# First attention layer: row-max tiles shifted four slots later across the step boundary, with matching moves of the transposes, mask columns and SP load order

A Trainium2 kernel in raw Bass, reviewed for correctness before it was run.

## The reference

~~~python
import numpy as np
import jax
import jax.numpy as jnp
def _softmax(x, axis=-1):
    return jax.nn.softmax(x, axis=axis)
def _gelu(x):
    return jax.nn.gelu(x, approximate=True)
def _silu(x):
    return jax.nn.silu(x)
def _sigmoid(x):
    return jax.nn.sigmoid(x)
def _layernorm(x, axis=-1, eps=1e-05):
    m = jnp.mean(x, axis=axis, keepdims=True)
    v = jnp.var(x, axis=axis, keepdims=True)
    return (x - m) / jnp.sqrt(v + eps)
def _scatter_add(tgt, idx, src, axis=0):
    return tgt.at[idx].add(src)
def _segment_sum(src, seg, n):
    return jax.ops.segment_sum(src, seg, n)
kernel_name = 'mk_cond_resid_d4_seqx_r4_d019be'
def setup_inputs(seed: int=0):
    np.random.seed(seed)
    _w = jnp.asarray
    def _rec_inputs():
        import jax
        import jax.numpy as jnp
        _rk = jax.random.key(seed)
        x = 7.22e-05 + 1 * jax.random.normal(jax.random.fold_in(_rk, 1), (16, 256, 512), jnp.float32)
        _lenS = 256 - jax.random.randint(jax.random.fold_in(_rk, 7), (16,), 0, max(1, 256 // 4) + 1, jnp.int32)
        _lenS2 = 256 - jax.random.randint(jax.random.fold_in(_rk, 8), (16,), 0, max(1, 256 // 4) + 1, jnp.int32)
        cond_2048 = jax.random.bernoulli(jax.random.fold_in(_rk, 11), 0.5063, (16, 512)).astype(jnp.float32)
        return (x, cond_2048)
    x, cond_2048 = _rec_inputs()
    def _L0_cond_setup():
        import jax, jax.numpy as jnp
        import numpy as np
        NH = 8
        NEG = -1e+30
        key = jax.random.key(seed)
        k1, k2, k3, k4 = jax.random.split(key, 4)
        B, D, T = (4, 256, 512)
        x = jax.random.normal(k1, (B, D, T), dtype=jnp.float32)
        mask = jax.random.randint(k2, (B, T), 0, 2).astype(jnp.float32)
        lim = float(np.sqrt(6.0 / (D + D)))
        Wq = jax.random.uniform(k3, (D, D), dtype=jnp.float32, minval=-lim, maxval=lim)
        Wo = jax.random.uniform(k4, (D, D), dtype=jnp.float32, minval=-lim, maxval=lim)
        return {'x': x, 'mask': mask, 'Wq': Wq, 'Wo': Wo}
    _L0_cond_all = _L0_cond_setup()
    _L0_cond_in = {k: v for k, v in _L0_cond_all.items() if k in ('Wq', 'Wo')}
    del _L0_cond_all
    def _L1_cond_setup():
        import jax, jax.numpy as jnp
        import numpy as np
        key = jax.random.key(seed)
        k1, k2 = jax.random.split(key)
        B, T, C, K = (4, 1024, 512, 4)
        x = jax.random.normal(k1, (B, T, C), dtype=jnp.float32)
        w = jax.random.normal(k2, (K, 1, C), dtype=jnp.float32) * 0.1
        return {'x': x, 'w': w}
    _L1_cond_all = _L1_cond_setup()
    _L1_cond_in = {k: v for k, v in _L1_cond_all.items() if k in ()}
    del _L1_cond_all
    def _L2_cond_setup():
        import jax, jax.numpy as jnp
        import numpy as np
        B, T, D = (16, 128, 512)
        key = jax.random.key(seed)
        k0, k1, k2, k3 = jax.random.split(key, 4)
        scale = 1.0 / np.sqrt(D)
        return {'initial_state': jax.random.normal(k0, (B, D), jnp.float32), 'inputs': jax.random.normal(k1, (B, T, D), jnp.float32), 'W_ih': jax.random.normal(k2, (D, 3 * D), jnp.float32) * scale, 'W_hh': jax.random.normal(k3, (D, 3 * D), jnp.float32) * scale, 'b_ih': jnp.zeros((3 * D,), jnp.float32), 'b_hh': jnp.zeros((3 * D,), jnp.float32)}
    _L2_cond_all = _L2_cond_setup()
    _L2_cond_in = {k: v for k, v in _L2_cond_all.items() if k in ('W_ih', 'W_hh', 'b_ih', 'b_hh')}
    del _L2_cond_all
    def _L3_cond_setup():
        import jax, jax.numpy as jnp
        import numpy as np
        import math
        D_MODEL = 256
        NUM_HEAD = 16
        NEG_INF = -1e+30
        key = jax.random.key(seed)
        k_x, k_m, k_q, k_k, k_v = jax.random.split(key, 5)
        B, C, T = (4, D_MODEL, 512)
        x = jax.random.normal(k_x, (B, C, T), dtype=jnp.float32)
        mask = (jax.random.uniform(k_m, (B, T)) < 0.9).astype(jnp.float32)
        limit = math.sqrt(6.0 / (C + C))
        Wq = jax.random.uniform(k_q, (C, C), minval=-limit, maxval=limit, dtype=jnp.float32)
        Wk = jax.random.uniform(k_k, (C, C), minval=-limit, maxval=limit, dtype=jnp.float32)
        Wv = jax.random.uniform(k_v, (C, C), minval=-limit, maxval=limit, dtype=jnp.float32)
        b = jnp.zeros((1,), dtype=jnp.float32)
        return {'x': x, 'mask': mask, 'Wq': Wq, 'Wk': Wk, 'Wv': Wv, 'b': b}
    _L3_cond_all = _L3_cond_setup()
    _L3_cond_in = {k: v for k, v in _L3_cond_all.items() if k in ('Wq', 'Wk', 'Wv', 'b')}
    del _L3_cond_all
    return {'x': x, 'cond_2048': cond_2048, 'L0_cond_Wq': _L0_cond_in['Wq'], 'L0_cond_Wo': _L0_cond_in['Wo'], 'L2_cond_W_ih': _L2_cond_in['W_ih'], 'L2_cond_W_hh': _L2_cond_in['W_hh'], 'L2_cond_b_ih': _L2_cond_in['b_ih'], 'L2_cond_b_hh': _L2_cond_in['b_hh'], 'L3_cond_Wq': _L3_cond_in['Wq'], 'L3_cond_Wk': _L3_cond_in['Wk'], 'L3_cond_Wv': _L3_cond_in['Wv'], 'L3_cond_b': _L3_cond_in['b']}
def reference(x, cond_2048, L0_cond_Wq, L0_cond_Wo, L2_cond_W_ih, L2_cond_W_hh, L2_cond_b_ih, L2_cond_b_hh, L3_cond_Wq, L3_cond_Wk, L3_cond_Wv, L3_cond_b):
    import jax
    import jax.numpy as jnp
    def _L0_cond_ref(x, mask, Wq, Wo):
        import jax, jax.numpy as jnp
        import numpy as np
        NH = 8
        NEG = -1e+30
        B, D, T = x.shape
        dk = D // NH
        scale = 1.0 / jnp.sqrt(jnp.asarray(dk, x.dtype))
        xt = jnp.transpose(x, (0, 2, 1))
        q = xt @ Wq.T
        qh = q.reshape(B, T, NH, dk).transpose(0, 2, 1, 3)
        scores = scale * jnp.einsum('bhqd,bhkd->bhqk', qh, qh)
        cmask = mask[:, None, None, :]
        rmask = mask[:, None, :, None]
        logits = (scores * cmask + (1.0 - cmask) * NEG) * rmask
        attn = jax.nn.softmax(logits, axis=-1)
        ctx = jnp.einsum('bhqk,bhkd->bhqd', attn, qh)
        ctx = ctx.transpose(0, 2, 1, 3).reshape(B, T, D)
        out = ctx @ Wo.T
        return jnp.transpose(out, (0, 2, 1))
    def _L1_cond_ref(x, w):
        import jax, jax.numpy as jnp
        import numpy as np
        K = w.shape[0]
        C = x.shape[-1]
        y = jax.lax.conv_general_dilated(x, w, window_strides=(1,), padding=[(K - 1, 0)], dimension_numbers=('NHC', 'HIO', 'NHC'), feature_group_count=C)
        return y
    def _L2_cond_ref(initial_state, inputs, W_ih, W_hh, b_ih, b_hh):
        import jax, jax.numpy as jnp
        import numpy as np
        B, T, D = (16, 128, 512)
        def cell(h, x):
            gi = x @ W_ih + b_ih
            gh = h @ W_hh + b_hh
            i_r, i_z, i_n = jnp.split(gi, 3, axis=-1)
            h_r, h_z, h_n = jnp.split(gh, 3, axis=-1)
            r = jax.nn.sigmoid(i_r + h_r)
            z = jax.nn.sigmoid(i_z + h_z)
            n = jnp.tanh(i_n + r * h_n)
            h_new = (1.0 - z) * n + z * h
            return (h_new, h_new)
        xs = jnp.swapaxes(inputs, 0, 1)
        _, hs = jax.lax.scan(cell, initial_state, xs)
        return jnp.swapaxes(hs, 0, 1)
    def _L3_cond_ref(x, mask, Wq, Wk, Wv, b):
        import jax, jax.numpy as jnp
        import numpy as np
        import math
        D_MODEL = 256
        NUM_HEAD = 16
        NEG_INF = -1e+30
        B, C, T = x.shape
        H = NUM_HEAD
        Dh = C // H
        def proj(W):
            y = jnp.einsum('oc,bct->bto', W, x)
            return y.reshape(B, T, H, Dh).transpose(0, 2, 1, 3)
        Q, K, V = (proj(Wq), proj(Wk), proj(Wv))
        att = jnp.einsum('bhqd,bhkd->bhqk', Q, K) * (1.0 / math.sqrt(Dh))
        att = att + b[0]
        m = mask[:, None, None, :]
        att = att * m + (1.0 - m) * NEG_INF
        att = jax.nn.softmax(att, axis=-1)
        y = jnp.einsum('bhqk,bhkd->bhqd', att, V)
        y = y.transpose(0, 2, 1, 3).reshape(B, T, C)
        return y.transpose(0, 2, 1)
    x = x + _L0_cond_ref(x, cond_2048, L0_cond_Wq, L0_cond_Wo)
    x = x + _L1_cond_ref(x, cond_2048[:, None, :])
    x = x + _L2_cond_ref(cond_2048, x, L2_cond_W_ih, L2_cond_W_hh, L2_cond_b_ih, L2_cond_b_hh)
    x = x + _L3_cond_ref(x, cond_2048, L3_cond_Wq, L3_cond_Wk, L3_cond_Wv, L3_cond_b)
    return x
_drawn_inputs = setup_inputs
def setup_inputs(seed=0):
    import zlib
    import numpy as np
    out = dict(_drawn_inputs(seed))
    spreads = {'L2_cond_b_ih': (0.0, 0.1), 'L2_cond_b_hh': (0.0, 0.289)}
    factors = {}
    for name, (base, spread) in spreads.items():
        noise = np.random.default_rng([zlib.crc32(name.encode()), seed]).standard_normal(out[name].shape)
        drawn = base * np.exp(spread * noise) if base else spread * noise
        out[name] = jnp.asarray(drawn.astype(out[name].dtype))
    for name, factor in factors.items():
        out[name] = (out[name] * factor).astype(out[name].dtype)
    return out
~~~

## The kernel before

This version passed the check below.

Parts that the change does not touch are left out, as marked.

~~~python
from contextlib import ExitStack
import math
import concourse.bass as bass
from concourse import mybir
F32 = mybir.dt.float32
BF16 = mybir.dt.bfloat16
F16 = mybir.dt.float16
ACT = mybir.ActivationFunctionType
ALU = mybir.AluOpType
AX_X = mybir.AxisListType.X
P = 128
B, C, T = 16, 256, 512
CC, TC = C // P, T // P
TAPS = 16
PAD = TAPS - 1
GATES = 3
NEG = -1e20
H0, D0 = 8, 32
H3, D3 = 16, 16
QW = 32
GH = 4
LAST = B - 1
REGION = 2 * 4 * H0 * T
CW = 32
CHUNKS = C // CW
UNIT = 2.0 ** 11
# ... lines 27 to 44 left out
class Ring:
    def __init__(self, tasks, taken, banks, place=None):
        self.tasks, self.taken, self.banks = tasks, taken, banks
        self.place = place or [n % len(banks) for n in range(len(tasks))]
    def bank(self, n):
        return self.banks[self.place[n]]
    def bank_of(self, kind, idx=0):
        return self.bank(next(i for i, t in enumerate(self.tasks) if t[1] == kind and t[2] == idx))
    def at(self, slot):
        return [(n, t) for n, t in enumerate(self.tasks) if t[0] == slot]
    def free(self, eng, s, n):
# ... lines 56 to 87 left out
def setup_part(nc, g):
    with ExitStack() as ctx:
        sb = lambda name, shape, dt: ctx.enter_context(nc.sbuf_tensor(name, shape, dt))
        sem = lambda name: ctx.enter_context(nc.semaphore(name))
# ... lines 92 to 109 left out
        def _(sp):
# ... lines 111 to 113 left out
            sp.wait_ge(rows_ready, 1)
            sp.dma_start(g.rows[0], rows_sb[:, :]).then_inc(rows_stored, 16)
            sp.wait_ge(bias_ready, 1)
            for slot, (rows, gate) in enumerate(((bias_sum, 0), (bias_f[0], 2), (bias_f[1], 2), (bias_sum, 1))):
                sp.dma_start(g.bias_dram[slot:slot + 1, :], rows[gate:gate + 1, :]).then_inc(bias_stored, 16)
            sp.wait_ge(unit_set, 1)
            sp.dma_start(g.unit, unit_sb[:, :]).then_inc(unit_stored, 16)
# ... lines 121 to 142 left out
            count = [0]
            def link(ins):
                count[0] += 1
                ins.then_inc(chain, 1)
                dve.wait_ge(chain, count[0])
            link(dve.tensor_scalar(inv_sb[:, :], cond_sb[:, :], -1.0, 1.0, ALU.mult, ALU.add))
            link(dve.tensor_scalar(rows_sb[:, :], inv_sb[:, :], NEG * math.sqrt(D0), None, ALU.mult))
            dve.wait_ge(condT_ready, 1)
            dve.tensor_copy(g.condT[:, :, :].rearrange("p k b -> p (k b)"), g.bank[0][:, 0:TC * TAPS])\
               .then_inc(rows_ready, 1)
            dve.wait_ge(bias_loaded, 32)
            dve.tensor_tensor(bias_sum[:, :], bias_f[0][:, :], bias_f[1][:, :], ALU.add).then_inc(bias_ready, 1)
def l0_part(nc, g):
    scale = 1.0 / math.sqrt(D0)
    SLOTS = 16
    AT = {"mtb": 1, "q1": 3, "v1": 5, "mta": 10, "q0": 11, "v0": 13, "out": 15, "reciprocal": 7, "sums": 10}
    SCALE = (11, 13)
    SEGS = 8
    NPART = 4
    with ExitStack() as ctx:
        sb = lambda name, shape, dt: ctx.enter_context(nc.sbuf_tensor(name, shape, dt))
        sem = lambda name: ctx.enter_context(nc.semaphore("l0_" + name))
        probs = sb("l0_probs", [P, 8, 2, T], F32)
        spare = Arena(g.region[:, 4 * TC * TC * GATES * P:])
        xin = spare.take([P, CC, T], F32)
        xres = sb("l0_xres", [P, CC, T], F32)
        mask_bc = Arena(g.region[:, REGION - 2 * T:]).take([P, T], F32)
        qu = spare.take([P, T], F32)
        kq = sb("l0_kq", [P, 2, CC, T], F32)
        v_sb = sb("l0_v", [P, 2, TC, C], F32)
        wq = sb("l0_wq", [P, CC, C], F32)
        wo = sb("l0_wo", [P, CC, C], F32)
        maxes = sb("l0_maxes", [P, 2, TC, GH], F32)
        rest = sb("l0_max_rest", [P, TC, GH], F32)
        spread = sb("l0_max_spread", [P, 2, TC, GH, QW], BF16)
# ... lines 178 to 189 left out
        rows_set, ones_ready, spread_set, ident_set = sem("rows_set"), sem("ones_ready"), sem("spread_set"), sem("ident_set")
        pad_set = sem("pad_set")
        x_loaded, xres_loaded, mask_loaded, keys_loaded = (
            sem("x_loaded"), sem("xres_loaded"), sem("mask_loaded"), sem("keys_loaded"))
        den_stored, den_read, rden_stored, rden_loaded = (
            sem("den_stored"), sem("den_read"), sem("rden_stored"), sem("rden_loaded"))
        kinds = ("st", "max", "q0", "q1", "v0", "v1", "mta", "mtb", "out")
        ready = {k: sem(k + "_ready") for k in kinds}
        taken = {k: sem(k + "_taken") for k in kinds}
        kq_done = [sem("kq0_done"), sem("kq1_done")]
        o_done, d_done, added = sem("o_done"), sem("d_done"), sem("added")
        split_chain, split_done, masks_set = sem("split_chain"), sem("split_done"), [sem("masks_lo_set"), sem("masks_hi_set")]
        o_taken, d_taken = sem("o_taken"), sem("d_taken")
        recip_done, ctx_ready = sem("recip_done"), sem("ctx_ready")
        conv_done = sem("conv_done")
        order = []
        for slot in range(SLOTS):
            order += [(slot, "st", slot, 0, 16), (slot, "max", slot, 1, 16)]
            for kind, off in (("mtb", 0), ("q1", 1), ("v1", 1), ("mta", 1), ("q0", 2), ("v0", 2), ("out", -1)):
                if AT[kind] == slot:
                    order.append((slot, kind, 0, off, 1))
        assert len(order) % len(pairs) == 0
        tasks = Ring(order, taken, pairs)
        block = ctx.enter_context(nc.Block())
        def max_tile(slot):
            return slot // 8, slot % 8 // 2, 1 - slot % 2
        @block.sync
        def _(sp):
            def load_x(b):
                sp.dma_start(xin[:, :, :], g.x[bass.ds(b, 1)].rearrange("o (c p) t -> p (o c) t", c=CC)).then_inc(x_loaded, 16)
            def load_mask(b):
                sp.dma_start(mask_bc[:, :], g.cond[bass.ds(b, 1), :].broadcast_to([P, T])).then_inc(mask_loaded, 16)
            def load_keys(b, par):
                sp.dma_start(key_rows[3:P:QW, par, :], g.rows[0, bass.ds(b, 1), :].broadcast_to([GH, T])).then_inc(keys_loaded, 16)
            def store_den(grp, count):
                wait(sp, d_taken, count)
                sp.dma_start(g.den_dram[GH * grp:GH * grp + GH, :], den_sb[0:P:QW, :]).then_inc(den_stored, 16)
            def load_rden(grp, count):
                wait(sp, ctx_ready, count)
                for j in range(GH):
                    sp.dma_start(rden_bc[QW * j:QW * j + QW, :],
                                 g.rden_dram[GH * grp + j:GH * grp + j + 1, :].broadcast_to([QW, T]))\
                      .then_inc(rden_loaded, 16)
            load_x(0)
            for n, w in enumerate((g.l0_wq, g.l0_wo)):
                sp.dma_start(w_raw[:, n, :].rearrange("p (m c) -> p m c", m=CC),
                             w.rearrange("(m p) c -> p m c", m=CC)).then_inc(w_loaded, 16)
            load_mask(0)
            sp.wait_ge(rows_set, 1)
            load_keys(0, 0)
            PAIRS = [(1, -1), (1, 0), (1, 1), (1, 2), (2, -2), (2, -1), (2, 0), (2, 1), (16, 0), (32, 0), (128, -128)]
            def step(s, par):
                if isinstance(s, int) and s > LAST:
                    wait(sp, ready["out"], s - 1)
                    sp.dma_start(xres[:, :, :], g.x[s - 1:s].rearrange("o (c p) t -> p (o c) t", c=CC)).then_inc(xres_loaded, 16)
                    return
                n = Counts(sp, s, PAIRS)
                if active(s, -1):
                    store_den(1, n(2, 0))
                    wait(sp, den_stored, n(32, 0))
                    sp.dma_start(den_c[:, :], g.den_dram[0:H0, :].rearrange("h (a n) -> (h a) n", n=H0 * T // P))\
                      .then_inc(den_read, 16)
                    wait(sp, recip_done, n(1, 0))
                    wait(sp, rden_loaded, n(128, -128))
                    sp.dma_start(g.rden_dram[0:H0, :].rearrange("h (a n) -> (h a) n", n=H0 * T // P), den_c[:, :])\
                      .then_inc(rden_stored, 16)
                    wait(sp, rden_stored, n(16, 0))
                    load_rden(0, n(2, -2))
                    wait(sp, ready["out"], n(1, -1))
                    if isinstance(s, int) and s == 1:
                        sp.wait_ge(w_turned, 2)
                    sp.dma_start(xres[:, :, :], g.x[bass.ds(s - 1, 1)].rearrange("o (c p) t -> p (o c) t", c=CC))\
                      .then_inc(xres_loaded, 16)
                if active(s, 1):
                    wait(sp, ready["st"], n(16, 0))
                if active(s, 2) and not (isinstance(s, int) and s == -2):
                    wait(sp, ready["q1"], n(1, 2))
                    load_x(s + 2)
                    wait(sp, kq_done[1], n(1, 2))
                    load_mask(s + 2)
                if active(s, 1) and not (isinstance(s, int) and s == -1):
                    load_keys(s + 1, 1 - par)
                if active(s, -1):
                    load_rden(1, n(2, -1))
                if active(s, 0) and not (isinstance(s, int) and s == LAST):
                    store_den(0, n(2, 1))
            pipeline(sp, step, LAST + 1)
        def sums_made(s, seg, hp):
            return 12 * s + 6 * (seg // 4) + 2 * (seg % 4 - 1) + hp + 1
        @block.gpsimd
        def _(pool):
            pool.memset(g.x1[:, :, :, 0:PAD], 0.0).then_inc(pad_set, 1)
            def set_masks(half, kind, b):
                count = b
                if not isinstance(b, int):
                    count = pool.snap(pool.to_reg(b))
                wait(pool, ready[kind], count)
                if not isinstance(b, int):
                    b = pool.snap(pool.to_reg(count + 0))
                pool.tensor_copy(spread[:, half, :, :, 3:4],
                                 g.condT[:, :, bass.ds(b, 1)].rearrange("p k (o u) -> p k o u", u=1).broadcast_to([P, TC, GH, 1]))\
                    .then_inc(masks_set[half], 1)
            def add_tiles(s, seg, hp):
                own, before = 2 * (seg % 4) + hp, 2 * (seg % 4 - 1) + hp
                wait(pool, o_done, SEGS * s + seg + 1)
                if seg % 4 > 1:
                    wait(pool, added, sums_made(s, seg - 1, hp))
                pool.tensor_tensor(probs[:, own, :, :], probs[:, own, :, :], probs[:, before, :, :], ALU.add).then_inc(added, 1)
            def step(s, par):
                if active(s, 1):
                    set_masks(0, "mta", s + 1)
                    set_masks(1, "mtb", s + 1)
                if active(s, 0) and s != LAST:
                    for seg in range(SEGS):
                        for hp in range(2 if seg % 4 else 0):
                            add_tiles(s, seg, hp)
            pool.wait_ge(spread_set, 1)
            pipeline(pool, step, LAST + 1)
        @block.scalar
        def _(act):
            def evac_max(half, kind, b):
                wait(act, ready[kind], b + 1)
                wait(act, ready["st"], 16 * b - 8 * (1 - half))
                act.activation(max_rows[:, half, :], tasks.bank_of(kind)[:, 0, :].bitcast(BF16)[:, 0:T], ACT.Copy)\
                   .then_inc(taken[kind], 1)
            def evac_q(idx, kind, b):
                wait(act, ready[kind], b + 1)
                wait(act, kq_done[1 - idx], b + idx)
                wait(act, ready["v1" if idx == 0 else "v0"], b + idx)
                act.activation(qu[:, :], tasks.bank_of(kind)[:, 0, :], ACT.Copy).then_inc(taken[kind], 1)
            def evac_v(idx, kind, b, par):
                wait(act, ready[kind], b + 1)
                wait(act, o_done, SEGS * (b - 2) + 4 * (idx + 1))
                act.activation(v_sb[:, par, :, idx * P:idx * P + P],
                               tasks.bank_of(kind)[:, 0, :].rearrange("p (k o) -> p k o", k=TC), ACT.Copy)\
                   .then_inc(taken[kind], 1)
            def load_gru_weights(n):
# ... lines 327 to 330 left out
            def load_gru_biases(j):
                act.wait_ge(kq_done[1], B)
                for slot in range(4):
                    rows = bass.AP(tensor=g.bias_dram.tensor, offset=g.bias_dram.offset + slot * T + j * QW,
# ... lines 335 to 337 left out
            def evac_sums(s, par, grp):
                wait(act, o_done, SEGS * s + 4 * (grp + 1))
                wait(act, ready["out"], s - 1)
                act.activation(ctx_sb[:, par, grp, :], o_ps[:, :], ACT.Copy).then_inc(o_taken, 1)
# ... lines 342 to 345 left out
            def step(s, par):
                for slot in range(SLOTS):
                    seg, hp = slot // 2, slot % 2
                    if active(s, 0):
# ... lines 350 to 353 left out
                        else:
                            wait(act, added, sums_made(s if seg >= 4 else s - 1, (seg + 4) % 8 + 1, hp))
                        wait(act, ready["st"], 16 * s + slot + 1)
                        act.activation(probs[:, 2 * (seg % 4) + hp, :, :], tasks.bank_of("st", slot)[:, :, :], ACT.Exp, scale=scale)\
                           .then_inc(taken["st"], 1)
                    if isinstance(s, int) and s in (0, 1):
                        load_gru_weights(SLOTS * s + slot)
# ... lines 361 to 391 left out
        def _(dve):
# ... lines 393 to 399 left out
            dve.tensor_copy(wo[:, :, :].rearrange("p c o -> p (c o)"), g.bank[1][:, :]).then_inc(w_taken, 1)
            def split(half, kind, b):
                n = 2 * b + half
                m = maxes[:, half, :, :]
                part = lambda i: spread[:, half, :, :, i]
                wait(dve, taken["max"], 16 * b + 8 * (half + 1))
                wait(dve, ready[kind], b)
                dve.tensor_copy(part(0), m).then_inc(split_chain, 1)
# ... lines 408 to 413 left out
                wait(dve, split_chain, 4 * n + 4)
                dve.tensor_copy(part(2), rest[:, :, :]).then_inc(split_done, 1)
            first = first_chunk(g)
            CONV = TAPS * TC
# ... lines 418 to 429 left out
                if slot == 0:
                    dve.wait_ge(taken["out"], B - 2)
                for m in range(min(3 * slot, CONV), min(3 * slot + 3, CONV)):
                    conv_tap(slice(0, B - 2), m, 0)
            def invert_last(grp):
                dve.wait_ge(d_done, 2 * LAST + 2 * (grp + 1))
                dve.wait_ge(den_stored, 16 * 2 * LAST)
                wait(dve, ctx_ready, 2 * LAST + grp if grp else 0)
                dve.reciprocal(den_sb[:, :], d_ps[:, :]).then_inc(d_taken, 1)
            def scale_last(grp):
                dve.wait_ge(d_taken, 2 * LAST + grp + 1)
                dve.wait_ge(o_taken, 2 * LAST + grp + 1)
                dve.tensor_tensor(ctx_sb[:, LAST % 2, grp, :], ctx_sb[:, LAST % 2, grp, :], den_sb[:, :], ALU.mult).then_inc(ctx_ready, 1)
            def step(s, par):
                for slot in range(SLOTS):
                    if active(s, 1):
                        half, qt, hp = max_tile(slot)
                        wait(dve, ready["max"], 16 * (s + 1) + slot + 1)
                        if slot % 8 == 0:
                            wait(dve, split_done, 2 * s + half + 1)
                        dve.tensor_reduce(maxes[:, half, qt, 2 * hp:2 * hp + 2], tasks.bank_of("max", slot)[:, :, :], AX_X, ALU.max)\
                           .then_inc(taken["max"], 1)
                        if slot % 8 == 7:
                            split(half, "mtb" if half else "mta", s + 1)
                    for kind, idx, off in (("q1", 1, 1), ("q0", 0, 2)):
                        if slot == AT[kind] and active(s, off):
                            b = s + off
                            wait(dve, taken[kind], b + 1)
                            wait(dve, mask_loaded, 16 * (b + 1))
                            wait(dve, ready["st"], 16 * (b - 2) + 8 * (idx + 1))
                            dve.tensor_tensor(kq[:, par if idx == 0 else 1 - par, idx, :], qu[:, :], mask_bc[:, :], ALU.mult)\
                               .then_inc(kq_done[idx], 1)
                    if isinstance(s, int) and (s, slot) in ((LAST, 10), (LAST + 1, 2)):
                        invert_last(s - LAST)
                    if isinstance(s, int) and (s, slot) in ((LAST, 14), (LAST + 1, 2)):
                        scale_last(s - LAST)
                    if isinstance(s, int) and s > LAST:
                        conv_early(SLOTS * (s - LAST) + slot)
                        continue
                    if slot == AT["reciprocal"] and active(s, -1):
                        wait(dve, den_read, 16 * s)
                        dve.reciprocal(den_c[:, :], den_c[:, :]).then_inc(recip_done, 1)
                    if slot in SCALE and active(s, -1):
                        grp = SCALE.index(slot)
                        wait(dve, rden_loaded, 16 * GH * (2 * (s - 1) + grp + 1))
                        wait(dve, o_taken, 2 * (s - 1) + grp + 1)
                        dve.tensor_tensor(ctx_sb[:, 1 - par, grp, :], ctx_sb[:, 1 - par, grp, :], rden_bc[:, :], ALU.mult)\
                           .then_inc(ctx_ready, 1)
                    if isinstance(s, int) and s >= LAST:
                        conv_early(SLOTS * (s - LAST) + slot)
            pipeline(dve, step, LAST + 1)
            dve.wait_ge(taken["out"], B)
# ... lines 482 to 484 left out
        def _(pe):
            keep_busy(pe, g, o_ps, 12)
            pe.wait_ge(w_loaded, 32)
            for n in range(2):
                for m in range(CC):
                    for c in range(CC):
                        last = pe.transpose(g.bank[n][:, c * C + m * P:c * C + m * P + P],
                                            w_raw[:, n, m * C + c * P:m * C + c * P + P], g.ident[:, :])
                last.then_inc(w_turned, 1)
            keep_busy(pe, g, o_ps, 3)
            pe.wait_ge(w_taken, 2)
            pe.wait_ge(ones_ready, 1)
            pe.wait_ge(ident_set, 1)
            def products(s, par, slot):
                seg, hp = slot // 2, slot % 2
                grp, kt = seg // 4, seg % 4
                half, qt, mp = max_tile(slot)
                at = {kind: next(n for n, t in enumerate(tasks.tasks) if t[1] == kind and t[2] == slot) for kind in ("st", "max")}
                if active(s, 0):
                    if slot % 8 == 0:
                        wait(pe, taken["mtb" if grp else "mta"], s + 1)
                        wait(pe, keys_loaded, 16 * (s + 1))
                    tasks.free(pe, s, at["st"])
                    for i in range(2):
                        row = QW * (2 * hp + i)
                        pe.matmul(tasks.bank(at["st"])[:, i, :], key_rows[row:row + NPART, par, kt * P:kt * P + P],
                                  max_rows[row:row + NPART, grp, :], start=True, stop=False)
                if active(s, 1):
                    if slot % 8 == 0:
                        wait(pe, kq_done[half], s + 2)
                    tasks.free(pe, s, at["max"])
                    for i in range(2):
                        rows = slice(QW * (2 * mp + i), QW * (2 * mp + i) + QW)
                        last = pe.matmul(tasks.bank(at["max"])[:, i, :], kq[rows, 1 - par, half, qt * P:qt * P + P],
                                         kq[rows, 1 - par, half, :], start=True, stop=True)
                    last.then_inc(ready["max"], 1)
                if active(s, 0):
                    for i in range(2):
                        rows = slice(QW * (2 * hp + i), QW * (2 * hp + i) + QW)
                        last = pe.matmul(tasks.bank(at["st"])[:, i, :], kq[rows, par, grp, kt * P:kt * P + P], kq[rows, par, grp, :],
                                         start=False, stop=True)
                    last.then_inc(ready["st"], 1)
            def weighted_sums(s, par, seg):
                grp, kt = seg // 4, seg % 4
                wait(pe, taken["st"], 16 * s + 2 * seg + 2)
                if kt == 0:
                    wait(pe, taken["v1" if grp else "v0"], s + 1)
                    wait(pe, o_taken, 2 * s + grp)
                for j in range(GH):
                    h = GH * grp + j
# ... lines 535 to 543 left out
            def denominators_last(n):
                grp = n // 2
                if n % 2 == 0:
                    pe.wait_ge(d_taken, 2 * LAST + grp)
                pe.wait_ge(taken["st"], 16 * LAST + 4 * n + 4)
                for seg in (2 * n, 2 * n + 1):
                    for j in range(GH):
# ... lines 551 to 553 left out
            def task(s, par, n, kind):
# ... lines 555 to 566 left out
                if kind in ("mta", "mtb"):
                    half, b = (0, s + 1) if kind == "mta" else (1, s)
                    wait(pe, split_done, 2 * b + half + 1)
                    wait(pe, masks_set[half], b + 1)
                    turned = out[:, 0, :].bitcast(BF16)
# ... lines 572 to 618 left out
def gru_part(nc, g):
    G2 = 2 * P
    HALF = B
    SWAP = [(i + HALF) % QW for i in range(QW)]
    with ExitStack() as ctx:
        sb = lambda name, shape, dt: ctx.enter_context(nc.sbuf_tensor(name, shape, dt))
        sem = lambda name: ctx.enter_context(nc.semaphore("gru_" + name))
# ... lines 626 to 643 left out
        N = C
        PAIRS = CW // 2
        CONV = (TAPS - 1) * TC
# ... lines 647 to 655 left out
        def _(pool):
# ... lines 657 to 660 left out
            def add(t, p):
# ... lines 662 to 668 left out
                pool.tensor_tensor(dst, dst, hT[:, q, :, HALF:QW], ALU.add).then_inc(added, 1)
            def pair_steps(pair, par, more=True, last=False):
                if more:
                    stage(pair + 1, 1 - par)
# ... lines 673 to 845 left out
def l3_part(nc, g):
    AUG = 3 * D3
    KMAX, KALL = AUG + 4, AUG + 7
    HALF = P // 2
    TOP, LOW = 2.0 ** 9, 65504.0
    SLOTS = 32
    SEGS = 16
    GROUPS, HH = H3 // GH, H3 // 2
    LOADS = 6
    AT = {("xn", 0): ((2, 2),), ("mtb", 0): ((4, 0),), ("xn", 1): ((6, 2),), ("q", 0): ((8, 2), (10, 2)), ("q", 1): ((12, 2), (14, 2)),
# ... lines 856 to 858 left out
    LAST_OUT = [(LAST, 11), (LAST, 19), (LAST, 27), (LAST + 1, 1)]
    FIRST = 4
    VW = D3 + 1
    DEN = H3 * T // P
    PLACES = (((0, 2), (1,)), ((0, 1), (2,)))
    STORES = 3
    with ExitStack() as ctx:
        sb = lambda name, shape, dt: ctx.enter_context(nc.sbuf_tensor(name, shape, dt))
        sem = lambda name: ctx.enter_context(nc.semaphore("l3_" + name))
# ... lines 868 to 924 left out
        PER = {"xn": 2, "q": 2, "k": 2, "v": 2, "mta": 1, "mtb": 1}
        def tile_at(slot):
            return (slot - FIRST) % SLOTS, 0 if slot < FIRST else 1
        def parts_at(slot):
# ... lines 929 to 937 left out
        def _(sp):
# ... lines 939 to 999 left out
            L = 16 * LOADS
            PAIRS = [(1, 0), (1, 2), (16, 0), (2, 2), (2, 3), (2, 4), (2, 5), (2, 6), (L, L), (L, 2 * L), (16, 16), (32, 32),
# ... lines 1002 to 1034 left out
            def step(s, par):
# ... lines 1036 to 1095 left out
                if active(s, 2):
                    wait(sp, st_ready, n(32, 32))
                    load_stack(s + 2, par, 1, n(L, 2 * L))
            def load_units(rows, w):
                n = rows.stop - rows.start
                for hf in range(2):
                    units = bass.AP(tensor=g.unit.tensor, offset=g.unit.offset, ap=[[0, n], [0, 2], [T, HH], [1, T]])
                    sp.dma_start(stack[HALF * hf + rows.start:HALF * hf + rows.stop, :, w, :, :], units).then_inc(units_loaded, 16)
            sp.dma_start(cond_sb[:, :], g.cond).then_inc(cond_loaded, 16)
            sp.dma_start(b_sb[:, 0:1], g.l3_b.rearrange("(o n) -> o n", o=1).broadcast_to([B, 1])).then_inc(cond_loaded, 16)
# ... lines 1106 to 1117 left out
        def _(pool):
# ... lines 1119 to 1136 left out
            def finish(s, par, grp):
# ... lines 1138 to 1142 left out
                pool.tensor_tensor(out_sb[:, grp % 2, :], out_sb[:, grp % 2, :], o_sb[:, par, grp, :], ALU.add).then_inc(scaled, 1)
            def split(w, n):
                wait(pool, part1_done, n + 1)
                pool.tensor_tensor(parts[w][:, 1, :, :], kq[w][:, :, :], parts[w][:, 0, :, :], ALU.subtract).then_inc(part3_done, 1)
            def step(s, par):
                if isinstance(s, int) and s > LAST:
# ... lines 1149 to 1166 left out
        def _(act):
# ... lines 1168 to 1171 left out
            def evac_sums(s, par, grp):
                wait(act, pv_done, SEGS * s + 4 * (grp + 1))
                wait(act, scaled, 4 * (s - 2) + grp + 1)
                act.activation(o_sb[:, par, grp, :], o_ps[:, :], ACT.Copy).then_inc(o_taken, 1)
            def part1(w):
                act.activation(parts[w][:, 0, :, :], kq[w][:, :, :], ACT.Copy).then_inc(part1_done, 1)
            def evac(s, par, kind, idx):
                if kind == "xn":
# ... lines 1180 to 1183 left out
                if kind == "q":
                    wait(act, ready["q"], 2 * (s + 2) + idx + 1)
                    wait(act, part3_done, 2 * (s + 2) - 1)
                    act.activation(kq[1][:, idx, :], task_ps[:, :], ACT.Copy, scale=factors[:, 1:2]).then_inc(taken["q"], 1)
                if kind == "v":
                    b, to = (s + 1, 1 - par) if idx == 0 else (s, par)
                    wait(act, ready["v"], 2 * b + idx + 1)
                    wait(act, pv_done, SEGS * (b - 1))
                    act.activation(v_sb[:, to, 2 * idx:2 * idx + 2, :, 0:D3].rearrange("p k h d -> p (k h) d"),
                                   task_ps[:, :].rearrange("p (n d) -> p n d", d=D3), ACT.Copy).then_inc(taken["v"], 1)
# ... lines 1194 to 1197 left out
            def step(s, par):
                for slot in range(SLOTS):
                    seg, hp = slot // 2, slot % 2
                    if active(s, 0):
                        wait(act, st_ready, SLOTS * s + slot + 1)
                        wait(act, pv_done, SEGS * s + seg - 1)
                        act.activation(probs[:, 2 * (seg % 2) + hp, :, :], pairs[ring.place[2 * slot]][:, :, :], ACT.Exp, scale=factors[:, 2:3])\
                           .then_inc(exp_done, 1)
# ... lines 1206 to 1223 left out
        def _(dve):
# ... lines 1225 to 1234 left out
            def finish_last(grp):
                dve.wait_ge(den_spread, grp + 1)
                wait(dve, last_chain, 2 * grp)
                dve.reciprocal(rden_last, task_ps[:, :]).then_inc(last_chain, 1)
                dve.wait_ge(last_chain, 2 * grp + 1)
                dve.tensor_tensor(o_sb[:, LAST % 2, grp, :], o_sb[:, LAST % 2, grp, :], rden_last, ALU.mult).then_inc(last_chain, 1)
# ... lines 1241 to 1243 left out
            def step(s, par):
                for slot in range(SLOTS):
# ... lines 1246 to 1257 left out
                    if slot == RECIPROCAL and active(s, -1) and not (isinstance(s, int) and s > LAST):
                        wait(dve, den_read, 16 * s)
                        dve.reciprocal(den_c[:, :], den_c[:, :]).then_inc(recip_done, 1)
                    tile, off = tile_at(slot)
                    if active(s, off):
                        head, qt = 2 * (tile // TC), tile % TC
                        half = head // HH
                        if tile % 16 == 0:
                            wait(dve, ready["mta" if half == 0 else "mtb"], s + off)
                        wait(dve, ready["max"], SLOTS * (s + off) + tile + 1)
                        dve.tensor_reduce(maxes[:, half, qt, head % HH:head % HH + 2], pairs[ring.place[2 * slot + 1]][:, :, :],
                                          AX_X, ALU.max).then_inc(taken["max"], 1)
            dve.wait_ge(g.l3_w_loaded, 48)
            dve.memset(cols[:, :], 0.0).then_inc(chain, 1)
            dve.wait_ge(chain, 1)
            dve.tensor_reduce(cols[:, 0:1], g.xmax[:, :, :], mybir.AxisListType.XY, ALU.max).then_inc(cols_ready, 1)
            for w in range(2):
                dve.tensor_reduce(cols[:, 1 + 2 * w:3 + 2 * w], w_raw[:, w, :, :], AX_X, ALU.add, apply_absolute_value=True)\
                   .then_inc(cols_ready, 1)
            dve.wait_ge(turned, 1)
            dve.tensor_reduce(tops[:, 0:1], g.bank[3][0:8, 0:P], AX_X, ALU.max).then_inc(tops_ready, 1)
            dve.wait_ge(tops_turned, 1)
            dve.wait_ge(cond_loaded, 32)
# ... lines 1281 to 1308 left out
        def _(pe):
# ... lines 1310 to 1322 left out
            pe.wait_ge(bound_ready, 1)
            pe.matmul(g.bank[3][:, 2 * P:2 * P + 4], one_row[:, :], bound[:, 0:4], start=True, stop=True).then_inc(spread_ready, 1)
            keep_busy(pe, g, g.bank[4], 16)
            pe.wait_ge(factors_ready, 1)
# ... lines 1327 to 1342 left out
            def weighted_sums(s, par, seg):
                grp, kt = seg // 4, seg % 4
                wait(pe, exp_done, SLOTS * s + 2 * seg + 2)
                if seg == 0:
                    wait(pe, taken["v"], 2 * (s + 1))
# ... lines 1348 to 1353 left out
            def maxima(s, par, slot):
# ... lines 1355 to 1362 left out
                for hf in range(2):
                    rows = slice(HALF * hf, HALF * hf + KMAX)
                    last = pe.matmul(pairs[ring.place[2 * slot + 1]][:, hf, :], stack[rows, of, 1, h, qt * P:qt * P + P],
                                     stack[rows, of, 0, h, :], start=True, stop=True)
                last.then_inc(ready["max"], 1)
            def task(s, par, kind, idx, part, done, off):
                n = next(n for n, t in enumerate(one.tasks) if t[1:3] == (kind, idx))
# ... lines 1370 to 1386 left out
                if kind in ("mta", "mtb"):
                    half, b = (0, s + 1) if kind == "mta" else (1, s)
                    wait(pe, taken["max"], SLOTS * b + 16 * (half + 1))
                    for qt in range(TC):
                        last = pe.transpose(out[0:HH, qt * P:qt * P + P], maxes[:, half, qt, :], g.ident[:, :])
                if done:
                    last.then_inc(ready[kind], 1)
            def spread_den(grp):
                if grp == 0:
                    pe.wait_ge(o_const, 2)
                    pe.wait_ge(taken["mtb"], B)
                    pe.wait_ge(taken["v"], 2 * B)
                pe.wait_ge(o_taken, 4 * LAST + grp + 1)
                wait(pe, last_chain, 2 * grp - 1)
                pe.matmul(task_ps[:, :], sel[:, :], o_sb[:, LAST % 2, grp, :], start=True, stop=True).then_inc(den_spread, 1)
            def step(s, par):
                for slot in range(SLOTS):
# ... lines 1404 to 1419 left out
def build(nc, x, cond, l0_wq, l0_wo, l2_wi, l2_wh, l2_bi, l2_bh, l3_wq, l3_wk, l3_wv, l3_b, out):
# ... lines 1421 to 1425 left out
    dram = lambda name, shape, dt: nc.dram_tensor(name, shape, dt, kind="Internal").ap()
# ... lines 1427 to 1435 left out
    with ExitStack() as ctx:
        g.region = ctx.enter_context(nc.sbuf_tensor("region", [P, REGION], BF16))
        g.gru_w_loaded = ctx.enter_context(nc.semaphore("gru_w_loaded"))
        g.l3_w_loaded = ctx.enter_context(nc.semaphore("l3_w_loaded"))
        g.gru_bias_loaded = ctx.enter_context(nc.semaphore("gru_bias_loaded"))
        g.gru_bias = Arena(g.region[:, REGION - 2 * 4 * P:]).take([P, 4, P], F32)
        g.ident = ctx.enter_context(nc.sbuf_tensor("ident", [P, P], F32))
        g.condT = ctx.enter_context(nc.sbuf_tensor("condT", [P, TC, B], F32))
        g.xmax = ctx.enter_context(nc.sbuf_tensor("xmax", [P, CHUNKS, TC], F32))
        g.early = ctx.enter_context(nc.sbuf_tensor("x1", [P, 2 * TC * B * (PAD + C)], BF16))
        g.x1 = g.early[:, :].bitcast(F32).rearrange("p (k b c) -> p k b c", k=TC, b=B)
        g.exp_ps = [ctx.enter_context(nc.psum_tensor(f"exp_ps{i}", [P, 2, T], F32)) for i in range(2)]
        g.bank = [g.exp_ps[i // 2][:, i % 2, :] for i in range(4)]
        g.bank45 = ctx.enter_context(nc.psum_tensor("bank45", [P, 2, T], F32))
        g.bank += [g.bank45[:, i, :] for i in range(2)]
        g.bank += [ctx.enter_context(nc.psum_tensor(f"bank{i}", [P, T], F32))[:, :] for i in range(6, 8)]
        setup_part(nc, g)
        l0_part(nc, g)
        g.xT = ctx.enter_context(nc.sbuf_tensor("xT", [P, TC, B, C], F32))
        gru_part(nc, g)
        l3_part(nc, g)
_INS = ["x", "cond_2048", "L0_cond_Wq", "L0_cond_Wo", "L2_cond_W_ih", "L2_cond_W_hh", "L2_cond_b_ih", "L2_cond_b_hh",
        "L3_cond_Wq", "L3_cond_Wk", "L3_cond_Wv", "L3_cond_b"]
def kernel(**inputs):
# ... lines 1460 to 1464 left out
    for name in _INS:
        a = np.ascontiguousarray(inputs[name])
        arrays[f"in_{name}"] = a
        args.append(nc.dram_tensor(f"in_{name}", a.shape, mybir.dt.from_np(a.dtype), kind="ExternalInput").ap())
    args.append(nc.dram_tensor("out_0", (B, C, T), F32, kind="ExternalOutput").ap())
# ... lines 1470 to 1473 left out
~~~

## The change

The change rotates the first layer's row-max pipeline by four slots. Tiles 0 to 11 of the next batch run in slots 4 to 15, and tiles 12 to 15 finish in slots 0 to 3 of the batch's own step, so the `q1` projection no longer sits so close to the tiles that need it. The `mtb`, `mta`, `v1` and `v0` tasks move to slots that suit the new order, and the Pool engine writes the upper mask columns later in its step. On the SP queue the loads of x, mask and key rows for coming batches now go ahead of the denominator round trip, so that they are not held up behind it.

~~~diff
--- before.py
+++ after.py
@@ -154,9 +154,10 @@
             dve.tensor_tensor(bias_sum[:, :], bias_f[0][:, :], bias_f[1][:, :], ALU.add).then_inc(bias_ready, 1)
 def l0_part(nc, g):
     scale = 1.0 / math.sqrt(D0)
     SLOTS = 16
-    AT = {"mtb": 1, "q1": 3, "v1": 5, "mta": 10, "q0": 11, "v0": 13, "out": 15, "reciprocal": 7, "sums": 10}
+    AT = {"mtb": 5, "q1": 3, "v1": 6, "mta": 13, "q0": 11, "v0": 14, "out": 15, "reciprocal": 7, "sums": 10}
+    FIRST = 4
     SCALE = (11, 13)
     SEGS = 8
     NPART = 4
     with ExitStack() as ctx:
@@ -201,19 +202,21 @@
         split_chain, split_done, masks_set = sem("split_chain"), sem("split_done"), [sem("masks_lo_set"), sem("masks_hi_set")]
         o_taken, d_taken = sem("o_taken"), sem("d_taken")
         recip_done, ctx_ready = sem("recip_done"), sem("ctx_ready")
         conv_done = sem("conv_done")
+        def tile_at(slot):
+            return (slot - FIRST) % SLOTS, 0 if slot < FIRST else 1
         order = []
         for slot in range(SLOTS):
-            order += [(slot, "st", slot, 0, 16), (slot, "max", slot, 1, 16)]
+            order += [(slot, "st", slot, 0, 16), (slot, "max", *tile_at(slot), 16)]
             for kind, off in (("mtb", 0), ("q1", 1), ("v1", 1), ("mta", 1), ("q0", 2), ("v0", 2), ("out", -1)):
                 if AT[kind] == slot:
                     order.append((slot, kind, 0, off, 1))
         assert len(order) % len(pairs) == 0
         tasks = Ring(order, taken, pairs)
         block = ctx.enter_context(nc.Block())
-        def max_tile(slot):
-            return slot // 8, slot % 8 // 2, 1 - slot % 2
+        def max_tile(tile):
+            return tile // 8, tile % 8 // 2, 1 - tile % 2
         @block.sync
         def _(sp):
             def load_x(b):
                 sp.dma_start(xin[:, :, :], g.x[bass.ds(b, 1)].rearrange("o (c p) t -> p (o c) t", c=CC)).then_inc(x_loaded, 16)
@@ -243,8 +246,17 @@
                     wait(sp, ready["out"], s - 1)
                     sp.dma_start(xres[:, :, :], g.x[s - 1:s].rearrange("o (c p) t -> p (o c) t", c=CC)).then_inc(xres_loaded, 16)
                     return
                 n = Counts(sp, s, PAIRS)
+                if active(s, 1):
+                    wait(sp, ready["st"], n(16, 0))
+                if active(s, 2) and not (isinstance(s, int) and s == -2):
+                    wait(sp, ready["q1"], n(1, 2))
+                    load_x(s + 2)
+                    wait(sp, kq_done[1], n(1, 2))
+                    load_mask(s + 2)
+                if active(s, 1) and not (isinstance(s, int) and s == -1):
+                    load_keys(s + 1, 1 - par)
                 if active(s, -1):
                     store_den(1, n(2, 0))
                     wait(sp, den_stored, n(32, 0))
                     sp.dma_start(den_c[:, :], g.den_dram[0:H0, :].rearrange("h (a n) -> (h a) n", n=H0 * T // P))\
@@ -259,17 +271,8 @@
                     if isinstance(s, int) and s == 1:
                         sp.wait_ge(w_turned, 2)
                     sp.dma_start(xres[:, :, :], g.x[bass.ds(s - 1, 1)].rearrange("o (c p) t -> p (o c) t", c=CC))\
                       .then_inc(xres_loaded, 16)
-                if active(s, 1):
-                    wait(sp, ready["st"], n(16, 0))
-                if active(s, 2) and not (isinstance(s, int) and s == -2):
-                    wait(sp, ready["q1"], n(1, 2))
-                    load_x(s + 2)
-                    wait(sp, kq_done[1], n(1, 2))
-                    load_mask(s + 2)
-                if active(s, 1) and not (isinstance(s, int) and s == -1):
-                    load_keys(s + 1, 1 - par)
                 if active(s, -1):
                     load_rden(1, n(2, -1))
                 if active(s, 0) and not (isinstance(s, int) and s == LAST):
                     store_den(0, n(2, 1))
@@ -297,11 +300,12 @@
                 pool.tensor_tensor(probs[:, own, :, :], probs[:, own, :, :], probs[:, before, :, :], ALU.add).then_inc(added, 1)
             def step(s, par):
                 if active(s, 1):
                     set_masks(0, "mta", s + 1)
-                    set_masks(1, "mtb", s + 1)
-                if active(s, 0) and s != LAST:
-                    for seg in range(SEGS):
+                for seg in range(SEGS):
+                    if seg == 3 and active(s, 1):
+                        set_masks(1, "mtb", s + 1)
+                    if active(s, 0) and s != LAST:
                         for hp in range(2 if seg % 4 else 0):
                             add_tiles(s, seg, hp)
             pool.wait_ge(spread_set, 1)
             pipeline(pool, step, LAST + 1)
@@ -441,17 +445,18 @@
                 dve.wait_ge(o_taken, 2 * LAST + grp + 1)
                 dve.tensor_tensor(ctx_sb[:, LAST % 2, grp, :], ctx_sb[:, LAST % 2, grp, :], den_sb[:, :], ALU.mult).then_inc(ctx_ready, 1)
             def step(s, par):
                 for slot in range(SLOTS):
-                    if active(s, 1):
-                        half, qt, hp = max_tile(slot)
-                        wait(dve, ready["max"], 16 * (s + 1) + slot + 1)
-                        if slot % 8 == 0:
-                            wait(dve, split_done, 2 * s + half + 1)
-                        dve.tensor_reduce(maxes[:, half, qt, 2 * hp:2 * hp + 2], tasks.bank_of("max", slot)[:, :, :], AX_X, ALU.max)\
+                    tile, ahead = tile_at(slot)
+                    if active(s, ahead):
+                        half, qt, hp = max_tile(tile)
+                        wait(dve, ready["max"], 16 * (s + ahead) + tile + 1)
+                        if tile % 8 == 0:
+                            wait(dve, split_done, 2 * (s + ahead - 1) + half + 1)
+                        dve.tensor_reduce(maxes[:, half, qt, 2 * hp:2 * hp + 2], tasks.bank_of("max", tile)[:, :, :], AX_X, ALU.max)\
                            .then_inc(taken["max"], 1)
-                        if slot % 8 == 7:
-                            split(half, "mtb" if half else "mta", s + 1)
+                        if tile % 8 == 7:
+                            split(half, "mtb" if half else "mta", s + ahead)
                     for kind, idx, off in (("q1", 1, 1), ("q0", 0, 2)):
                         if slot == AT[kind] and active(s, off):
                             b = s + off
                             wait(dve, taken[kind], b + 1)
@@ -497,10 +502,11 @@
             pe.wait_ge(ident_set, 1)
             def products(s, par, slot):
                 seg, hp = slot // 2, slot % 2
                 grp, kt = seg // 4, seg % 4
-                half, qt, mp = max_tile(slot)
-                at = {kind: next(n for n, t in enumerate(tasks.tasks) if t[1] == kind and t[2] == slot) for kind in ("st", "max")}
+                tile, ahead = tile_at(slot)
+                half, qt, mp = max_tile(tile)
+                at = {kind: next(n for n, t in enumerate(tasks.tasks) if t[0] == slot and t[1] == kind) for kind in ("st", "max")}
                 if active(s, 0):
                     if slot % 8 == 0:
                         wait(pe, taken["mtb" if grp else "mta"], s + 1)
                         wait(pe, keys_loaded, 16 * (s + 1))
@@ -508,16 +514,17 @@
                     for i in range(2):
                         row = QW * (2 * hp + i)
                         pe.matmul(tasks.bank(at["st"])[:, i, :], key_rows[row:row + NPART, par, kt * P:kt * P + P],
                                   max_rows[row:row + NPART, grp, :], start=True, stop=False)
-                if active(s, 1):
-                    if slot % 8 == 0:
-                        wait(pe, kq_done[half], s + 2)
+                if active(s, ahead):
+                    if tile % 8 == 0:
+                        wait(pe, kq_done[half], s + ahead + 1)
                     tasks.free(pe, s, at["max"])
+                    of = (par + ahead) % 2
                     for i in range(2):
                         rows = slice(QW * (2 * mp + i), QW * (2 * mp + i) + QW)
-                        last = pe.matmul(tasks.bank(at["max"])[:, i, :], kq[rows, 1 - par, half, qt * P:qt * P + P],
-                                         kq[rows, 1 - par, half, :], start=True, stop=True)
+                        last = pe.matmul(tasks.bank(at["max"])[:, i, :], kq[rows, of, half, qt * P:qt * P + P],
+                                         kq[rows, of, half, :], start=True, stop=True)
                     last.then_inc(ready["max"], 1)
                 if active(s, 0):
                     for i in range(2):
                         rows = slice(QW * (2 * hp + i), QW * (2 * hp + i) + QW)
~~~

## The check

The check is the build for the chip, then a run in the instruction-level simulator with its race detector on. The run must end, and the outputs must be finite and agree with the reference within bounds. The ways it can end:

A. it passes
B. a data race: two accesses to the same memory (SBUF, PSUM or DRAM) that nothing orders, a PSUM bank conflict among them
C. a semaphore race: a wait that different increments can meet, or an increment or clear that is not ordered with a wait and can change what the wait sees
D. deadlock or hang: instructions wait on each other for ever, whether the build finds the cycle, the simulator stops, or the run times out
E. NaN or inf turns up in an output or on the way
F. wrong values: finite, but they differ from the reference by more than the check allows
G. a read of memory that was never written or still holds another tile's data, or an access out of bounds
H. the build refuses the kernel: no space, an operand or instruction that the hardware rules do not allow, or a check of the builder such as low-precision accumulation
I. the chip stops the program with an error

## The review, before the run

**Tile mapping and counts.** `tile_at(slot)` gives tiles 12..15 with offset 0 in slots 0..3, and tiles 0..11 with offset 1 in slots 4..15. Batch 0 gets tiles 0..11 in step -1 (`taken["max"]` 1..12) and 12..15 in step 0 (13..16). Batch 15 ends in step 15, slot 3. The DVE wait `16 * (s + ahead) + tile + 1` matches this. Safe.

**`kq`.** `of = (par + ahead) % 2` selects the batch's own half. The `q1` product of batch s+2 overwrites `kq[:, par, 1]` in step s+1, slot 3, after `ready["st"]` reaches 16s+16. PE issues tiles 12..15 of batch s earlier, in slots 0..3 of step s. Half 0 is protected in the same way. Safe.

**`maxes`, `spread`, splits.** Splits still run in order n = 2b + half: half 1 of batch s at slot 3, half 0 of batch s+1 at slot 11. The wait `2 * (s + ahead - 1) + half + 1` names the previous split of the same half. `mtb` (slot 5) and `mta` (slot 13) follow their splits, and the consuming st groups start at slot 8 and at slot 0 of the next step. Safe.

**Pool.** At `seg == 3` it waits for `mtb` of batch s, which PE issues at slot 5. That task needs DVE slots 3 and 4 and masks set one step earlier, and none of the adds still to come. Step -1 still sets both halves. No cycle.

**PSUM ring.** There are still 39 entries over three pairs. For example `mtb` (13) follows tile 0 (10), `v1` (16) follows `mtb`, `v0` (35) follows `mta` (32), and `out` (38) follows `v0`. Every predecessor is an earlier slot. The body of `free` is not shown, but the old version already needed it to skip inactive tasks. Tile parity equals slot parity, so st and max still use different row groups.

**SP order.** `load_x` and `load_mask` keep their direct waits on `ready["q1"]` and `kq_done[1]`. The denominator chain now starts after DVE slot 3, still before the reciprocal at slot 7. No cycle.

**`keys_loaded`: the least trusted place.** Every `load_keys` adds 16 to one semaphore, and PE waits for `16 * (s + 1)` at slots 0 and 8. Since SP never waits on `keys_loaded` itself, the next load must therefore not be issued until PE has observed the previous one.

- For s = 0..13, `wait(sp, ready["q1"], n(1, 2))` precedes `load_keys(s + 1, 1 - par)`. PE issues that `q1` at slot 3 of step s, after its slot-0 wait, so the loads are ordered.
- At s = 14, `active(s, 2)` is false, because batch 16 does not exist. Only `wait(sp, ready["st"], n(16, 0))` remains, which is 224. That is the last st of batch 13, issued in step 13, before PE waits for `keys_loaded` 240.

In the old order the denominator block came first. It contains `wait(sp, recip_done, n(1, 0))`, the DVE reciprocal at slot 7 of step 14, which follows `ready["max"]` from PE slot 7 and so follows the 240 wait. The move removes that ordering.

SP never waits on `keys_loaded` itself, so the DMA for batch 15 is issued with nothing to prove that the DMA for batch 14 was seen. PE's wait for 240 starts from 224, and either DMA's increments can help to meet it. The Trainium skill's page "DMA: Bandwidth & Descriptors" says completion on one issuing queue is not FIFO, and that two DMAs in flight on one semaphore can satisfy a wait early.

The `key_rows` halves differ, so the two DMA writes do not collide. In ordinary timing batch 14's keys land long before, so values would probably be right. The ordering defect is in the semaphore. A checker might instead report PE's read of `key_rows` against the batch 14 DMA, or accept the pattern if it treats one queue's completions as ordered.

**Numerics.** The arithmetic, dtypes and shapes do not change.

Chances: A 21%, B 9%, C 60%, D 5%, E 1%, F 2%, G 1%, H 1%, I 0%.

Forecast: C

## The result

The version failed with a semaphore race.

~~~text
SemaphoreRace: PE (I-7331) waits for semaphore $127 l0_keys_loaded >= 240, which can be met by SP (I-469) (incremented it to 240) and also by SP (I-493) (incremented it to 256): on hardware the wait may pass after either.
~~~

## The repair

A later version passed the same check. Against the failing version:

~~~diff
--- before.py
+++ after.py
@@ -241,43 +241,43 @@
             sp.wait_ge(rows_set, 1)
             load_keys(0, 0)
             PAIRS = [(1, -1), (1, 0), (1, 1), (1, 2), (2, -2), (2, -1), (2, 0), (2, 1), (16, 0), (32, 0), (128, -128)]
             def step(s, par):
                 if isinstance(s, int) and s > LAST:
                     wait(sp, ready["out"], s - 1)
                     sp.dma_start(xres[:, :, :], g.x[s - 1:s].rearrange("o (c p) t -> p (o c) t", c=CC)).then_inc(xres_loaded, 16)
                     return
                 n = Counts(sp, s, PAIRS)
-                if active(s, 1):
-                    wait(sp, ready["st"], n(16, 0))
                 if active(s, 2) and not (isinstance(s, int) and s == -2):
                     wait(sp, ready["q1"], n(1, 2))
                     load_x(s + 2)
                     wait(sp, kq_done[1], n(1, 2))
                     load_mask(s + 2)
-                if active(s, 1) and not (isinstance(s, int) and s == -1):
-                    load_keys(s + 1, 1 - par)
                 if active(s, -1):
                     store_den(1, n(2, 0))
                     wait(sp, den_stored, n(32, 0))
                     sp.dma_start(den_c[:, :], g.den_dram[0:H0, :].rearrange("h (a n) -> (h a) n", n=H0 * T // P))\
                       .then_inc(den_read, 16)
                     wait(sp, recip_done, n(1, 0))
                     wait(sp, rden_loaded, n(128, -128))
                     sp.dma_start(g.rden_dram[0:H0, :].rearrange("h (a n) -> (h a) n", n=H0 * T // P), den_c[:, :])\
                       .then_inc(rden_stored, 16)
                     wait(sp, rden_stored, n(16, 0))
                     load_rden(0, n(2, -2))
                     wait(sp, ready["out"], n(1, -1))
                     if isinstance(s, int) and s == 1:
                         sp.wait_ge(w_turned, 2)
                     sp.dma_start(xres[:, :, :], g.x[bass.ds(s - 1, 1)].rearrange("o (c p) t -> p (o c) t", c=CC))\
                       .then_inc(xres_loaded, 16)
+                if active(s, 1):
+                    wait(sp, ready["st"], n(16, 0))
+                if active(s, 1) and not (isinstance(s, int) and s == -1):
+                    load_keys(s + 1, 1 - par)
                 if active(s, -1):
                     load_rden(1, n(2, -1))
                 if active(s, 0) and not (isinstance(s, int) and s == LAST):
                     store_den(0, n(2, 1))
             pipeline(sp, step, LAST + 1)
         def sums_made(s, seg, hp):
             return 12 * s + 6 * (seg // 4) + 2 * (seg % 4 - 1) + hp + 1
         @block.gpsimd
         def _(pool):
~~~

## Which parts matter

Each of these was run through the same check:

- only the part of the repair at lines 250 to 251 (from `if active(s, 1):`) of the failing version: failed with a data race ("RaceCondition: Single-core race (core 0) / WRITE(l0_key_rows) without proper synchronization with prior op READ(l0_key_rows) which is PE instruction #2444, but this WRITE is only synchronized with PE instructions through #2439. The current op is SDMA packets on HWDGE queue of SP (qSPDynamicHW) engines 0,1,2,3 (#228 on engine 0). / Prior Instruction I-7255 :  PE Matmult wait:S[l0_q0_taken]>=16 out=[dt.float32@exp_ps0_set:[[1024, 128], [1, 512]]] in=[dt.bfloat16@l0_max_rows_set+66048:[[1024, 4], [1, 512]], dt.bfloat16@l0_key_rows_set+66304:[[1024, 4], [1, ")
- only the part of the repair at lines 257 to 258 (from `if active(s, 1) and not (isinstance(s, int) and s == -1):`) of the failing version: deadlocked ("DeadlockException: Deadlock detected! / simulate(): machine quiescent with 10 timeline(s) still parked — deadlock: /   core 0 I-1169: parked on SemWait { wait: SyncWait { sync_type: semaphore, id: 132, ant_name: Some("l0_st_ready"), wait_mode: sem_ge_imm, wait_value: Some(17), wait_reg: None }, receive_overhead_ns: 8 }")
- only the part of the repair at lines 275 to 275 (from `if active(s, -1):`) of the failing version: failed with a data race ("RaceCondition: Single-core race (core 0) / WRITE(l0_key_rows) without proper synchronization with prior op WRITE(l0_key_rows) that updates l0_keys_loaded to 32, but this WRITE only waited on l0_keys_loaded >= 16. Both are SDMA packets (numbered per (queue, engine) ring, over the whole run, in the order their producers registered them): prior is packets on HWDGE queue of SP (qSPDynamicHW) engines 0,1,2,3 (#18 on engine 0); current is packets on HWDGE queue of SP (qSPDynamicHW) engines 0,1,2,3 (#19 on engine 0): same ring (engine 0), but no packet from #18")
- the repair without its part at lines 250 to 251 (from `if active(s, 1):`) of the failing version: passed the check
- the repair without its part at lines 257 to 258 (from `if active(s, 1) and not (isinstance(s, int) and s == -1):`) of the failing version: failed with a data race ("RaceCondition: Single-core race (core 0) / WRITE(l0_key_rows) without proper synchronization with prior op WRITE(l0_key_rows) that updates l0_keys_loaded to 32, but this WRITE only waited on l0_keys_loaded >= 16. Both are SDMA packets (numbered per (queue, engine) ring, over the whole run, in the order their producers registered them): prior is packets on HWDGE queue of SP (qSPDynamicHW) engines 0,1,2,3 (#18 on engine 0); current is packets on HWDGE queue of SP (qSPDynamicHW) engines 0,1,2,3 (#19 on engine 0): same ring (engine 0), but no packet from #18")
- the repair without its part at lines 275 to 275 (from `if active(s, -1):`) of the failing version: deadlocked ("DeadlockException: Deadlock detected! / simulate(): machine quiescent with 10 timeline(s) still parked — deadlock: /   core 0 I-1155: parked on SemWait { wait: SyncWait { sync_type: semaphore, id: 132, ant_name: Some("l0_st_ready"), wait_mode: sem_ge_imm, wait_value: Some(17), wait_reg: None }, receive_overhead_ns: 8 }")

## Why

**The fault.** The change moved three things on the SP queue above the denominator block: `wait(sp, ready["st"], n(16, 0))`, the x and mask loads, and `load_keys(s + 1, 1 - par)`. Moving the key load removed the only ordering shown in the last step that issues one.

All key loads count on one semaphore. `load_keys(0, 0)` brings `keys_loaded` to 16, and the load in step s brings it to 16(s + 2). Step 13 loads batch 14 and reaches 240; step 14 loads batch 15 and reaches 256. PE in step s runs `wait(pe, keys_loaded, 16 * (s + 1))`, so the value 240 belongs to step 14. The message names exactly these values: a wait for 240, an increment to 240 and one to 256.

As SP never waits on `keys_loaded` itself, the increment to 256 must not be issued before PE has passed its wait for 240. In steps 0 to 13 `wait(sp, ready["q1"], n(1, 2))` ensures the corresponding order: that `q1` is issued at PE slot 3, after the slot-0 wait of the same step.

In step 14 `active(s, 2)` is false, since there is no batch 16, and that wait is skipped. What stands before the load is the `st` wait for 16 × 14 = 224. This is the last st product of batch 13, issued in step 13, before PE reaches the wait for 240. Nothing orders the increment to 256 after it.

**What removes it.** The repair moves `load_keys` back below the denominator block and leaves the x and mask loads early. In step 14 SP then passes `wait(sp, recip_done, n(1, 0))`, value 14, before the key load.

One complete chain is visible:
- PE passes the slot-0 wait for 240.
- PE runs max tile 3 of batch 15 in slot 7 and `ready["max"]` reaches 16 × 15 + 4 = 244.
- DVE waits for 244 at slot 7, and then runs the slot-7 reciprocal.
- SP sees `recip_done` and issues the load.

This is a real ordering, so the repair cures the fault and does not only silence the check.

**What the part runs decide.** The cure is one move made of two parts, the deletion at 257 to 258 and the insertion at 275.
- With the deletion but no insertion, both runs deadlocked. PE in step 1 needs `keys_loaded` 32, which comes first in code before the st products of batch 1. Only `load_keys(0, 0)` was issued, so the count stays at 16. The parked wait for `l0_st_ready` 17 needs the first of those products.
- With the insertion but no deletion, both runs failed with a write-write race. Each step loads its keys twice; the early load of step 0 brings the count to 32, and the later one had only the ordering of 16.
- Removing the early `st` wait at 250 to 251 is not needed: the repair without it passed. Done alone it is harmful. The load stays early and loses its `st` wait, and a write to `key_rows` then races with a PE read. That wait protects the buffer's reuse; it does not put the increment to 256 behind the wait for 240.

The tile rotation, the new `AT` slots, the Pool's `set_masks` order and the early x and mask loads stay in the passing version. They do not cause the fault by themselves.

**Not settled.** Whether the `st` wait is still needed once the load sits below the denominator block was not run. Keeping the early load with an added SP wait in step 14, for instance on `ready["q1"]`, was not run either. PE waits for 240 at slot 0 and at slot 8, and the message does not say which one is I-7331.

## On a chip

It could do harm, though the timing makes it unlikely. The Trainium skill's "DMA: Bandwidth & Descriptors" page says that on the hardware-generated path the sequencer posts the increments of unused engines at once and that two DMAs in flight on one semaphore can meet a wait early; the part-run messages show key-row writes on four engines, so two such loads could lift 224 by 24 with no data landed, and PE would read stale keys of batch 12. It needs the load from step 13 to be still in flight when SP issues the one in step 14, after the last st product of batch 13, and no run shows that.

## The review in hindsight

The review forecast C and named the semaphore, the step and the wait for 240 before the run. The deciding step was not to accept the ordering found for most trips but to try it on the last one: "At s = 14, `active(s, 2)` is false, because batch 16 does not exist." It then worked out what remained, the `st` wait for 224, and placed that product in step 13, before the wait for 240.

It also asked what the old order had supplied without saying so, and found `wait(sp, recip_done, n(1, 0))` and the DVE chain through slot 7. The repair restores exactly that ordering.

Its remark that a checker might report PE's read of `key_rows` instead was a fair hedge, but the values in the message show that the shared count was what was refused. The tile counts, the splits and the Pool order, in which it found no fault, are untouched by the repair. No real flaw shows.

## What to carry to other kernels

When a DMA issue is moved earlier in a queue, list the waits it used to follow and ask which of them ordered its semaphore increment behind the consumer's previous wait, even if they were written for another buffer. Work this out again for the first and last trips, where a guarded wait may drop out while the load it protected still runs. A wait that protects the reuse of a buffer need not order the semaphore: here the `st` wait covered `key_rows`, and the count still raced.
